# Session-conditioned GELU MLP residual, then masked state-space long convolution

A Trainium2 kernel in raw Bass, and a series of changes to it. Each change is traced through the code, then its result is given.

Stage 1 takes 64 batch pairs in eight steps of eight: the scalar and pool engines write the scaled fp16 high parts of `xt` into `xs`, the vector engine writes the low parts, the tensor engine multiplies by per-session weights, the scalar engine applies Gelu, and the vector engine adds the second matmul's result into `xt`, which goes to `x1_dram`. Meanwhile the pool, scalar and vector engines build exponential and trigonometric tables, from which the tensor engine forms the convolution kernel after five steps; its fp16 halves go to `k_dram`. Stage 2 walks 64 channels: it transposes each channel, splits it, convolves it with Toeplitz tiles read from `k_dram`, unscales it and merges it under a length mask. The order is kept by counting semaphores, with eight slots of `xt`, four of `xs` and four of `toep`.

## The inputs

The reference program's inputs, by name, type and shape:

~~~text
x: float32 [128, 64, 1024]
itok_B_0_7: int32 [128]
itok_B_2182_4065: int32 [128]
itok_B_78_3631: int32 [128]
_lenS: int32 [128]
L0_cond_W_sess: float32 [8, 64, 128]
L0_cond_b_sess: float32 [8, 128]
L0_cond_W2: float32 [128, 64]
L0_cond_b2: float32 [64]
L1_cond_log_dt: float32 [64]
L1_cond_C: float32 [64, 64, 2]
L1_cond_log_A_real: float32 [64, 64]
L1_cond_A_imag: float32 [64, 64]
L1_cond_D: float32 [64]
~~~

## The kernel

This version passes the check below.

~~~python
import math
from contextlib import ExitStack
import concourse.bass as bass
from concourse import mybir
ALU = mybir.AluOpType
ACT = mybir.ActivationFunctionType
AX_X = mybir.AxisListType.X
F32 = mybir.dt.float32
F16 = mybir.dt.float16
I32 = mybir.dt.int32
P = 128
SCALE = 256.0
UNSCALE = 1.0 / (SCALE * SCALE)
MAGIC = 12582912.0
TWO_PI_PARTS = (6.28125, 0.0019353071795864769)
LN2_PARTS = (0.693359375, -2.12194440054691e-04)
PI_BELOW = 3.1415925
def build_cond_residual(
    nc: bass.Bass,
    x: bass.AP,
    session_ids: bass.AP,
    seq_lens: bass.AP,
    conv_lens: bass.AP,
    channel_counts: bass.AP,
    W_sess: bass.AP,
    b_sess: bass.AP,
    W2: bass.AP,
    b2: bass.AP,
    log_dt: bass.AP,
    C: bass.AP,
    log_A_real: bass.AP,
    A_imag: bass.AP,
    D: bass.AP,
    out: bass.AP,
):
    B, H, T = x.shape
    S, _, HID = W_sess.shape
    N = A_imag.shape[1]
    assert B == P and HID == P and 2 * H == P and 2 * N == P
    HALF = T // 2
    PAIRS = B // 2
    NB = T // P
    TA = TB = 32
    LOW, HIGH = 4, 8
    TIMES = 2 * (LOW + HIGH)
    assert TA * TB == T and HALF == 512 and LOW * HIGH == TA == TB
    KROW = T + P
    x1_dram = nc.dram_tensor("x1_scratch", (H, B, T), F32).ap()
    k_scratch = nc.dram_tensor("k_halves", (2, H, KROW), F16)
    k_dram = k_scratch.ap()
    NX = 8
    NS = 4
    NT = 4
    AHEAD = 2
    with ExitStack() as ctx:
        def sb(name, shape, dt):
            return ctx.enter_context(nc.sbuf_tensor(name, shape, dt))
        def sem(name):
            return ctx.enter_context(nc.semaphore(name))
        psum = ctx.enter_context(nc.psum_tensor("psum", [P, 8, HALF], F32))
        ident = sb("ident", [P, P], F32)
        iota_t = sb("iota_t", [P, T], F32)
        chan_of_part = sb("chan_of_part", [P, 1], F32)
        part_index = sb("part_index", [P, 1], F32)
        sid_i = sb("sid_i", [P, B], I32)
        cnt_i = sb("cnt_i", [P, B], I32)
        seq_i = sb("seq_i", [P, B], I32)
        len_i = sb("len_i", [P, 1], I32)
        sid_f = sb("sid_f", [P, B], F32)
        cnt_f = sb("cnt_f", [P, B], F32)
        seq_f = sb("seq_f", [P, B], F32)
        seq_pair = sb("seq_pair", [P, PAIRS], F32)
        len_f = sb("len_f", [P, 1], F32)
        live = sb("live", [P, B], F32)
        w_offset_f = sb("w_offset_f", [1, B], F32)
        w_offset = sb("w_offset", [1, B], I32)
        channel_scale = sb("channel_scale", [P, PAIRS], F32)
        scale_now = sb("scale_now", [P, NX], F32)
        onehot = sb("onehot", [S, B], F32)
        bs_sb = sb("bs_sb", [S, HID], F32)
        bias_all = sb("bias_all", [P, B], F32)
        w2_sb = sb("w2_sb", [P, H], F32)
        b2_col = sb("b2_col", [P, 1], F32)
        seq_min = sb("seq_min", [1, 2], F32)
        seq_min_i = sb("seq_min_i", [1, 1], I32)
        ws_raw = sb("ws_raw", [P, S, HID], F32)
        w_tab = sb("w_tab", [P, S, 2, HID], F16)
        zeros16 = sb("zeros16", [H, P], F16)
        par = sb("par", [H, 4 * N], F32)
        par2 = sb("par2", [H, 4, 2, N], F32)
        parT = sb("parT", [P, 4, H], F32)
        ex = sb("ex", [P, 2, H], F32)
        small = sb("small", [P, 28, H], F32)
        expo = sb("expo", [P, 4, H], F32)
        times = sb("times", [P, TIMES], F32)
        tab_im = sb("tab_im", [P, H, TIMES], F32)
        tab_re = sb("tab_re", [P, H, TIMES], F32)
        tab_c = sb("tab_c", [P, H, TIMES], F32)
        tab_k = sb("tab_k", [P, H, TIMES], F32)
        low = sb("low", [P, 4, H, LOW], F32)
        gmat = sb("gmat", [P, H, TA], F32)
        emat = sb("emat", [P, H, TB], F32)
        outer = sb("outer", [P, H, TA], F32)
        is_top = sb("is_top", [P, 1], F32)
        is_bottom = sb("is_bottom", [P, 1], F32)
        k_hi = sb("k_hi", [TA, H, TB], F16)
        k_lo = sb("k_lo", [TA, H, TB], F16)
        d_all = sb("d_all", [TA, H], F32)
        is_last = sb("is_last", [TA, 1], F32)
        d_last = sb("d_last", [TA, H], F32)
        xt = sb("xt", [P, NX, T], F32)
        xs = sb("xs", [P, NS, 2, T], F16)
        hid = sb("hid", [P, 2, 2, T], F32)
        tmp = sb("tmp", [P, T], F32)
        toep = sb("toep", [P, NT, 2, T], F16)
        u_hi = sb("u_hi", [P, 2, NB, P], F16)
        u_lo = sb("u_lo", [P, 2, NB, P], F16)
        ys = sb("ys", [P, 2, T], F32)
        s_ids = sem("s_ids")
        s_par = sem("s_par")
        s_wraw = sem("s_wraw")
        s_small = sem("s_small")
        s_iota = sem("s_iota")
        s_ident0 = sem("s_ident0")
        s_ident = sem("s_ident")
        s_chain = sem("s_chain")
        s_onehot = sem("s_onehot")
        s_biasmm = sem("s_biasmm")
        s_bias = sem("s_bias")
        s_zeros = sem("s_zeros")
        s_offset = sem("s_offset")
        s_scale = sem("s_scale")
        s_wsplit = sem("s_wsplit")
        s_par2 = sem("s_par2")
        s_parT = sem("s_parT")
        s_tables = sem("s_tables")
        s_abs2 = sem("s_abs2")
        s_re = sem("s_re")
        s_inv = sem("s_inv")
        s_pool = sem("s_pool")
        s_parC = sem("s_parC")
        s_trig = sem("s_trig")
        s_gmat = sem("s_gmat")
        s_kmm = sem("s_kmm")
        s_ksplit = sem("s_ksplit")
        s_kstored = sem("s_kstored")
        x_loaded = [sem(f"x_loaded{n}") for n in range(NX)]
        x1_stored = [sem(f"x1_stored{n}") for n in range(NX)]
        scale_copied = sem("scale_copied")
        hi_by_act = [sem(f"hi_by_act{j}") for j in range(2)]
        hi_by_pool = sem("hi_by_pool")
        x_split = sem("x_split")
        h_ready = sem("h_ready")
        gelu_done = sem("gelu_done")
        o_ready = sem("o_ready")
        x1_ready = sem("x1_ready")
        t_loaded = [sem(f"t_loaded{n}") for n in range(NT)]
        c_loaded = [sem(f"c_loaded{n}") for n in range(NX)]
        out_stored = [sem(f"out_stored{n}") for n in range(NX)]
        turned = sem("turned")
        u_hi_done = sem("u_hi_done")
        u_split = sem("u_split")
        conv_done = sem("conv_done")
        y_scaled = sem("y_scaled")
        out_ready = sem("out_ready")
        mask_ready = sem("mask_ready")
        act_passed = sem("act_passed")
        pool_passed = sem("pool_passed")
        dve_passed = sem("dve_passed")
        tmp_done = sem("tmp_done")
        def hid_banks(j):
            return psum[:, 2 * j:2 * j + 2, :]
        def mlp_banks(s):
            return psum[:, 4 + 2 * (s % 2):6 + 2 * (s % 2), :]
        def flat(banks):
            return banks.rearrange("p a n -> p (a n)")
        def turn_bank(q):
            return psum[:, q, :]
        def y_banks(h):
            return psum[:, 2 + 2 * (h % 2):4 + 2 * (h % 2), :].rearrange("p a n -> p (a n)")
        mask = psum[:, 6:8, :].rearrange("p a n -> p (a n)")
        small_col = {}
        def sm(name):
            if name not in small_col:
                small_col[name] = len(small_col)
            return small[:, small_col[name], :]
        kpsum = psum[0:TA, 4:8, :].rearrange("p a n -> p (a n)").rearrange("p (h b) -> p h b", b=TB)
        STEPS = PAIRS // NX
        K_STEP = 5
        RECIPROCAL_STEP = 2
        POOL_TURN = 4
        POOL_PAIR = POOL_TURN * NX
        CSTEPS = H // NX
        block = ctx.enter_context(nc.Block())
        @block.sync
        def _(sp):
            for j in range(2):
                sp.dma_start(ws_raw[j * H:(j + 1) * H, :, :], W_sess.rearrange("s c d -> c s d")).then_inc(s_wraw, 16)
            def load_x(p, slot):
                sp.dma_start(xt[:, slot, :], x[bass.ds(2 * p, 2)].rearrange("b c t -> (b c) t")).then_inc(x_loaded[slot], 16)
            def store_x1(p, slot):
                for j in range(2):
                    sp.dma_start(x1_dram[:, bass.ds(2 * p + j, 1), :].rearrange("c b t -> (c b) t"),
                                 xt[j * H:(j + 1) * H, slot, :]).then_inc(x1_stored[slot], 16)
            def stage1_step(i, first, last):
                for s in range(NX):
                    p = i * NX + s
                    sp.wait_ge(x1_ready, p + 1)
                    store_x1(p, s)
                    if not (last and s > 0):
                        nxt = (s + NX - 1) % NX
                        if not (first and s == 0):
                            sp.wait_ge(x1_stored[nxt], 32 * (i + (1 if s > 0 else 0)))
                            load_x(p + NX - 1, nxt)
            def store_kernel():
                sp.wait_ge(s_zeros, 1)
                sp.wait_ge(s_ksplit, 2)
                for half, src in enumerate((k_hi, k_lo)):
                    sp.dma_start(k_dram[half, :, 0:T].rearrange("h (a b) -> a h b", b=TB), src[:]).then_inc(s_kstored, 16)
                    sp.dma_start(k_dram[half, :, T:KROW], zeros16[:]).then_inc(s_kstored, 16)
            for s in range(NX):
                load_x(s, s)
            stage1_step(0, True, False)
            with sp.Fori(1, K_STEP + 1) as i:
                stage1_step(i, False, False)
            store_kernel()
            with sp.Fori(K_STEP + 1, STEPS - 1) as i:
                stage1_step(i, False, False)
            stage1_step(STEPS - 1, False, True)
            def load_toeplitz(h, slot):
                row = k_dram[:, bass.ds(h, 1), :]
                sp.dma_start(toep[:, slot % NT, :, :], bass.AP(k_scratch, row.offset, [[1, P], [H * KROW, 2], [1, T]])
                             ).then_inc(t_loaded[slot % NT], 16)
            def load_channel(h, slot):
                sp.dma_start(xt[:, slot, :], x1_dram[bass.ds(h, 1)].rearrange("a b t -> (a b) t")).then_inc(c_loaded[slot], 16)
            def store_out(h, slot):
                sp.dma_start(out[:, bass.ds(h, 1), :].rearrange("b a t -> (b a) t"), xt[:, slot, :]).then_inc(out_stored[slot], 16)
            def stage2_step(i, first, last):
                for s in range(NX):
                    h = i * NX + s
                    sp.wait_ge(out_ready, h + 1)
                    store_out(h, s)
                    if not (last and s > 0) and not (first and s == 0):
                        nxt = (s + NX - 1) % NX
                        sp.wait_ge(out_stored[nxt], 16 * (i + (1 if s > 0 else 0)))
                        load_channel(h + NX - 1, nxt)
                    if not (last and s + NT >= NX):
                        load_toeplitz(h + NT, s)
            sp.wait_ge(s_kstored, 64)
            for s in range(NT):
                load_toeplitz(s, s)
            for s in range(NX):
                sp.wait_ge(x1_stored[s], 32 * STEPS)
            for s in range(NX):
                load_channel(s, s)
            stage2_step(0, True, False)
            with sp.Fori(1, CSTEPS - 1) as i:
                stage2_step(i, False, False)
            stage2_step(CSTEPS - 1, False, True)
            for s in range(NX):
                sp.wait_ge(out_stored[s], 16 * CSTEPS)
        @block.gpsimd
        def _(pool):
            nc.gpsimd.iota(iota_t[:], pattern=[[1, T]], base=0, channel_multiplier=0,
                           allow_small_or_imprecise_dtypes=True).then_inc(s_iota, 1)
            at = 0
            for unit in (1, TB):
                for step_, n in ((unit, LOW), (unit * LOW, HIGH)):
                    nc.gpsimd.iota(times[:, at:at + n], pattern=[[-step_, n]], base=step_ * (n - 1), channel_multiplier=0,
                                   allow_small_or_imprecise_dtypes=True).then_inc(s_iota, 1)
                    at += n
            nc.gpsimd.iota(part_index[:], pattern=[[0, 1]], base=0, channel_multiplier=1,
                           allow_small_or_imprecise_dtypes=True).then_inc(s_iota, 1)
            nc.gpsimd.memset(ident[:], 0.0).then_inc(s_ident0, 1)
            pool.wait_ge(s_ident0, 1)
            nc.gpsimd.affine_select(out=ident[:], in_=ident[:], compare_op=ALU.not_equal, fill=1.0, base=0,
                                    pattern=[[-1, P]], channel_multiplier=1).then_inc(s_ident, 1)
            done = [0]
            def link(ins):
                done[0] += 1
                ins.then_inc(s_pool, 1)
                pool.wait_ge(s_pool, done[0])
            mul = lambda o, a, b: nc.gpsimd.tensor_tensor(o, a, b, ALU.mult)
            add = lambda o, a, b: nc.gpsimd.tensor_tensor(o, a, b, ALU.add)
            sub = lambda o, a, b: nc.gpsimd.tensor_tensor(o, a, b, ALU.subtract)
            line = lambda o, a, m, c: nc.gpsimd.tensor_scalar(o, a, m, c, ALU.mult, ALU.add)
            shifted = lambda o, a, c, m: nc.gpsimd.tensor_scalar(o, a, c, m, ALU.add, ALU.mult)
            scaled = lambda o, a, m: nc.gpsimd.tensor_scalar(o, a, m, 1.0, ALU.mult, ALU.mult)
            pool.wait_ge(s_parC, 1)
            pool.wait_ge(s_par, 64)
            link(scaled(ex[:, 1, :], parT[:, 0, :], 1.0))
            v = ex[:]
            k = expo[:, 0:2, :]
            acc = expo[:, 2:4, :]
            link(line(k, v, 1.0 / math.log(2.0), MAGIC))
            link(shifted(k, k, -MAGIC, 1.0))
            for part in LN2_PARTS:
                link(scaled(acc, k, -part))
                link(add(v, v, acc))
            link(line(acc, v, 1.0 / math.factorial(7), 1.0 / math.factorial(6)))
            for n in range(5, -1, -1):
                link(mul(acc, acc, v))
                link(shifted(acc, acc, 1.0 / math.factorial(n), 1.0))
            link(shifted(v.bitcast(I32), k, 127.0, float(1 << 23)))
            link(mul(ex[:], acc, v))
            dt, rate = ex[:, 0, :], ex[:, 1, :]
            a_im, c_re, c_im = parT[:, 1, :], parT[:, 2, :], parT[:, 3, :]
            mul(sm("im"), a_im, dt)
            scaled(sm("a_re"), rate, -1.0)
            mul(sm("aim2"), a_im, a_im)
            link(mul(sm("abs2"), rate, rate))
            add(sm("abs2"), sm("abs2"), sm("aim2")).then_inc(s_abs2, 1)
            mul(sm("re"), sm("a_re"), dt).then_inc(s_re, 1)
            pool.wait_ge(s_re, 1)
            def over_times(v):
                return (v.unsqueeze(2).to_broadcast([P, H, TIMES]), times[:].unsqueeze(1).to_broadcast([P, H, TIMES]))
            mul(tab_re[:], *over_times(sm("re")))
            link(mul(tab_im[:], *over_times(sm("im"))))
            link(line(tab_k[:], tab_im[:], 1.0 / (2.0 * math.pi), MAGIC))
            link(nc.gpsimd.tensor_scalar(tab_k[:], tab_k[:], -MAGIC, -TWO_PI_PARTS[0], ALU.add, ALU.mult))
            link(add(tab_im[:], tab_im[:], tab_k[:]))
            link(nc.gpsimd.tensor_scalar(tab_k[:], tab_k[:], TWO_PI_PARTS[1] / TWO_PI_PARTS[0], 1.0, ALU.mult, ALU.mult))
            link(add(tab_im[:], tab_im[:], tab_k[:]))
            nc.gpsimd.tensor_scalar(tab_im[:], tab_im[:], PI_BELOW, -PI_BELOW, ALU.min, ALU.max).then_inc(s_tables, 1)
            pool.wait_ge(s_trig, 6)
            link(mul(tab_c[:], tab_c[:], tab_c[:]))
            mul(tab_im[:], tab_im[:], tab_re[:])
            link(line(tab_c[:], tab_c[:], -2.0, 1.0))
            link(mul(tab_c[:], tab_c[:], tab_re[:]))
            b_low, b_high, a_low, a_high = (slice(0, LOW), slice(LOW, LOW + HIGH), slice(LOW + HIGH, 2 * LOW + HIGH),
                                            slice(2 * LOW + HIGH, TIMES))
            u, v, w, z = (low[:, k] for k in range(4))
            def over_high(dst, high):
                shape = [P, H, HIGH, LOW]
                spread_low = lambda t: t.unsqueeze(2).to_broadcast(shape)
                spread_high = lambda t: t[:, :, high].unsqueeze(3).to_broadcast(shape)
                split = lambda t: t.rearrange("p h (x y) -> p h x y", y=LOW)
                mul(split(dst), spread_low(u), spread_high(tab_c))
                link(mul(split(outer[:]), spread_low(v), spread_high(tab_im)))
                return add(dst, dst, outer[:])
            scaled(u, tab_c[:, :, b_low], is_top[:, 0:1])
            scaled(w, tab_im[:, :, b_low], is_bottom[:, 0:1])
            scaled(v, tab_c[:, :, b_low], is_bottom[:, 0:1])
            link(scaled(z, tab_im[:, :, b_low], is_top[:, 0:1]))
            add(u, u, w)
            link(sub(v, v, z))
            link(over_high(emat[:], b_high))
            pool.wait_ge(s_inv, 1)
            mul(sm("em1"), sm("inv_t"), sm("t_step"))
            link(mul(sm("sin2"), sm("sin_half"), sm("sin_half")))
            line(sm("cos"), sm("sin2"), -2.0, 1.0)
            link(line(sm("exp"), sm("em1"), 2.0, 1.0))
            mul(sm("er"), sm("em1"), sm("cos"))
            link(mul(sm("ei"), sm("exp"), sm("sin")))
            sub(sm("er"), sm("er"), sm("sin2"))
            link(scaled(sm("ei"), sm("ei"), 0.5))
            scaled(sm("inv"), sm("inv"), 4.0)
            mul(sm("zr"), sm("er"), sm("a_re"))
            mul(sm("zr2"), sm("ei"), a_im)
            mul(sm("zi"), sm("ei"), sm("a_re"))
            link(mul(sm("zi2"), sm("er"), a_im))
            add(sm("zr"), sm("zr"), sm("zr2"))
            link(sub(sm("zi"), sm("zi"), sm("zi2")))
            mul(sm("zr"), sm("zr"), sm("inv"))
            link(mul(sm("zi"), sm("zi"), sm("inv")))
            mul(sm("er"), c_re, sm("zr"))
            mul(sm("zr2"), c_im, sm("zi"))
            mul(sm("ei"), c_re, sm("zi"))
            link(mul(sm("zi2"), c_im, sm("zr")))
            sub(sm("er"), sm("er"), sm("zr2"))
            link(add(sm("ei"), sm("ei"), sm("zi2")))
            negated = lambda o, a, m: nc.gpsimd.tensor_scalar(o, a, m, -1.0, ALU.mult, ALU.mult)
            scaled(sm("p_top"), sm("er"), is_top[:, 0:1])
            negated(sm("q_top"), sm("ei"), is_top[:, 0:1])
            negated(sm("gp"), sm("ei"), is_bottom[:, 0:1])
            link(negated(sm("gq"), sm("er"), is_bottom[:, 0:1]))
            add(sm("gp"), sm("gp"), sm("p_top"))
            link(add(sm("gq"), sm("gq"), sm("q_top")))
            per_mode = lambda t: sm(t).unsqueeze(2).to_broadcast([P, H, LOW])
            mul(u, tab_c[:, :, a_low], per_mode("gp"))
            mul(w, tab_im[:, :, a_low], per_mode("gq"))
            mul(v, tab_c[:, :, a_low], per_mode("gq"))
            link(mul(z, tab_im[:, :, a_low], per_mode("gp")))
            add(u, u, w)
            link(sub(v, v, z))
            over_high(gmat[:], a_high).then_inc(s_gmat, 1)
            pool.wait_ge(s_gmat, 1)
            def copy_scales(i):
                nc.gpsimd.tensor_copy(scale_now[:], channel_scale[:, bass.ds(i * NX, NX)]).then_inc(scale_copied, 1)
            def split_hi(i, s):
                p = i * NX + s
                pool.wait_ge(x_loaded[s], 16 * (i + 1))
                pool.wait_ge(h_ready, 2 * (p - NS) + 2)
                if s == 0:
                    pool.wait_ge(scale_copied, i - POOL_TURN + 1)
                pool.sem_inc(pool_passed, 1)
                nc.gpsimd.tensor_scalar(xs[H:P, s % NS, 1, :], xt[H:P, s, :], scale_now[H:P, s:s + 1], 1.0,
                                        ALU.mult, ALU.mult).then_inc(hi_by_pool, 1)
            def step(i, first):
                if not first:
                    pool.wait_ge(hi_by_pool, NX * i - POOL_PAIR)
                copy_scales(i)
                for s in range(NX):
                    split_hi(i, s)
            step(POOL_TURN, True)
            with pool.Fori(POOL_TURN + 1, STEPS) as i:
                step(i, False)
        @block.scalar
        def _(act):
            for ap, src in ((sid_i, session_ids), (cnt_i, channel_counts), (seq_i, seq_lens)):
                act.dma_start(ap[:], src.partition_broadcast(P)).then_inc(s_ids, 16)
            act.dma_start(len_i[:], conv_lens.rearrange("(b a) -> b a", a=1)).then_inc(s_ids, 16)
            for ap, src in ((par[:, 0:N], log_A_real), (par[:, N:2 * N], A_imag),
                            (par[:, 2 * N:4 * N], C.rearrange("h n z -> h (n z)")), (ex[:, 0, :], log_dt.partition_broadcast(P))):
                act.dma_start(ap, src).then_inc(s_par, 16)
            act.dma_start(bs_sb[:], b_sess).then_inc(s_small, 16)
            act.dma_start(w2_sb[:], W2).then_inc(s_small, 16)
            for j in range(2):
                act.dma_start(b2_col[j * H:(j + 1) * H, :], b2.rearrange("(s a) -> s a", a=1)).then_inc(s_small, 16)
            act.dma_start(d_all[:], D.partition_broadcast(TA)).then_inc(s_small, 16)
            def split_hi(i, s, j, first):
                p = i * NX + s
                q = slice(j * H, (j + 1) * H)
                act.wait_ge(x_loaded[s], 16 * (i + 1))
                if not (first and s < NS):
                    act.wait_ge(h_ready, 2 * (p - NS) + 2)
                act.sem_inc(act_passed, 1)
                nc.scalar.activation(xs[q, s % NS, j, :], xt[q, s, :], ACT.Copy,
                                     scale=channel_scale[q, bass.ds(p, 1)]).then_inc(hi_by_act[j], 1)
            def step(i, first, last):
                for s in range(NX):
                    p = i * NX + s
                    for j in range(2):
                        act.wait_ge(h_ready, 2 * p + j + 1)
                        if j == 0 and not (first and s < 2):
                            act.wait_ge(o_ready, p - 1)
                        act.sem_inc(act_passed, 1)
                        nc.scalar.activation(hid[:, s % 2, j, :], flat(hid_banks(j)), ACT.Gelu,
                                             bias=bias_all[:, bass.ds(2 * p + j, 1)],
                                             scale=UNSCALE).then_inc(gelu_done, 1)
                        over, slot = divmod(s + AHEAD + 1, NX)
                        static = isinstance(i, int)
                        if not (last and over) and (j == 0 or static and p + AHEAD + 1 < POOL_PAIR):
                            split_hi(i + over, slot, j, first and not over)
            act.wait_ge(s_scale, 1)
            for s in range(AHEAD + 1):
                for j in range(2):
                    split_hi(0, s, j, True)
            act.wait_ge(s_bias, 1)
            step(0, True, False)
            step(1, False, False)
            act.wait_ge(s_re, 1)
            nc.scalar.activation(sm("t_step"), sm("re"), ACT.Tanh, scale=0.5).then_inc(s_trig, 1)
            act.wait_ge(s_tables, 1)
            nc.scalar.activation(tab_re[:], tab_re[:], ACT.Exp).then_inc(s_trig, 1)
            one = LOW - 2
            nc.scalar.activation(sm("sin_half"), tab_im[:, :, one], ACT.Sin, scale=0.5).then_inc(s_trig, 1)
            nc.scalar.activation(sm("sin"), tab_im[:, :, one], ACT.Sin).then_inc(s_trig, 1)
            nc.scalar.activation(tab_c[:], tab_im[:], ACT.Sin, scale=0.5).then_inc(s_trig, 1)
            act.wait_ge(s_trig, 5)
            nc.scalar.activation(tab_im[:], tab_im[:], ACT.Sin).then_inc(s_trig, 1)
            for i in range(2, POOL_TURN):
                step(i, False, False)
            with act.Fori(POOL_TURN, STEPS - 1) as i:
                step(i, False, False)
            step(STEPS - 1, False, True)
            def split_hi(i, s, first):
                h = i * NX + s
                for q in range(2):
                    act.wait_ge(turned, 2 * h + q + 1)
                    if q == 0 and not (first and s < 2):
                        act.wait_ge(conv_done, h - 1)
                    nc.scalar.activation(u_hi[:, s % 2, q * (NB // 2):(q + 1) * (NB // 2), :].rearrange("p k b -> p (k b)"),
                                         turn_bank(q), ACT.Copy, scale=SCALE).then_inc(u_hi_done, 1)
            def unscale(h, s, first):
                act.wait_ge(conv_done, h + 1)
                if not (first and s < 2):
                    act.wait_ge(out_ready, h - 1)
                y = y_banks(s)
                nc.scalar.activation(ys[:, s % 2, :], bass.AP(y.tensor, y.offset + T - 1, [y.ap[0], [-1, T]]), ACT.Copy, scale=UNSCALE).then_inc(y_scaled, 1)
            def step2(i, first, last):
                for s in range(NX):
                    if s < NX - 1:
                        split_hi(i, s + 1, first)
                    elif not last:
                        split_hi(i + 1, 0, False)
                    unscale(i * NX + s, s, first)
            split_hi(0, 0, True)
            step2(0, True, False)
            with act.Fori(1, CSTEPS - 1) as i:
                step2(i, False, False)
            step2(CSTEPS - 1, False, True)
        @block.vector
        def _(dve):
            chain = [0]
            def link(ins):
                chain[0] += 1
                ins.then_inc(s_chain, 1)
                dve.wait_ge(s_chain, chain[0])
            V = nc.vector
            V.memset(zeros16[:], 0.0).then_inc(s_zeros, 1)
            dve.wait_ge(s_par, 64)
            c_parts = par[:, 2 * N:4 * N].rearrange("h (n z) -> h n z", z=2)
            for k, v in enumerate((par[:, 0:N], par[:, N:2 * N], c_parts[:, :, 0], c_parts[:, :, 1])):
                ins = V.tensor_copy(par2[:, k], v.unsqueeze(1).to_broadcast([H, 2, N]))
            ins.then_inc(s_par2, 1)
            dve.wait_ge(s_iota, 6)
            V.tensor_scalar(is_bottom[:], part_index[:], float(N), None, ALU.is_ge)
            V.tensor_scalar(is_top[:], part_index[:], float(N), None, ALU.is_lt)
            V.tensor_scalar(is_last[:], part_index[0:TA, :], float(TA - 1), None, ALU.is_equal)
            dve.wait_ge(s_parT, 1)
            V.tensor_copy(parT[:], psum[:, 6, 0:4 * H].rearrange("p (k h) -> p k h", k=4)).then_inc(s_parC, 1)
            dve.wait_ge(s_ids, 64)
            V.tensor_copy(chan_of_part[0:H, :], part_index[0:H, :])
            V.tensor_scalar(chan_of_part[H:P, :], part_index[H:P, :], float(-H), None, ALU.add)
            V.tensor_copy(sid_f[:], sid_i[:])
            V.tensor_copy(cnt_f[:], cnt_i[:])
            V.tensor_copy(len_f[:], len_i[:])
            link(V.tensor_copy(seq_f[:], seq_i[:]))
            for j in range(2):
                q = slice(j * H, (j + 1) * H)
                V.tensor_copy(seq_pair[q, :], seq_f[q, :].rearrange("p (n j) -> p n j", j=2)[:, :, j])
            link(V.tensor_reduce(seq_min[:, 0:1], seq_f[0:1, :], AX_X, ALU.min))
            link(V.tensor_copy(seq_min_i[:], seq_min[:, 0:1]))
            V.tensor_scalar(onehot[:], sid_f[0:S, :], part_index[0:S, 0:1], None, ALU.is_equal).then_inc(s_onehot, 1)
            V.tensor_scalar(w_offset_f[:], sid_f[0:1, :], float(S - 1), 0.0, ALU.min, ALU.max)
            link(V.tensor_scalar(live[:], cnt_f[:], chan_of_part[:, 0:1], SCALE, ALU.is_gt, ALU.mult))
            V.tensor_scalar(w_offset[:], w_offset_f[:], 2.0 * HID, None, ALU.mult).then_inc(s_offset, 1)
            for j in range(2):
                q = slice(j * H, (j + 1) * H)
                ins = V.tensor_copy(channel_scale[q, :], live[q, :].rearrange("p (n j) -> p n j", j=2)[:, :, j])
            ins.then_inc(s_scale, 1)
            dve.wait_ge(s_wraw, 32)
            link(V.tensor_scalar(w_tab[:, :, 0, :], ws_raw[:], SCALE, None, ALU.mult))
            V.scalar_tensor_tensor(out=w_tab[:, :, 1, :], in0=ws_raw[:], scalar=SCALE, in1=w_tab[:, :, 0, :],
                                   op0=ALU.mult, op1=ALU.subtract).then_inc(s_wsplit, 1)
            dve.wait_ge(s_biasmm, 1)
            V.tensor_copy(bias_all[:], psum[:, 7, 0:B]).then_inc(s_bias, 1)
            def reciprocals():
                dve.wait_ge(s_abs2, 1)
                dve.wait_ge(s_trig, 1)
                link(V.tensor_scalar(sm("one_minus_t"), sm("t_step"), -1.0, 1.0, ALU.mult, ALU.add))
                V.reciprocal(sm("inv"), sm("abs2"))
                V.reciprocal(sm("inv_t"), sm("one_minus_t")).then_inc(s_inv, 1)
            def split_kernel():
                dve.wait_ge(s_small, 80)
                link(V.tensor_scalar(d_last[:], d_all[:], 1.0, is_last[:, 0:1], ALU.add, ALU.mult))
                dve.wait_ge(s_kmm, 1)
                link(V.tensor_tensor(kpsum[:, :, TB - 1], kpsum[:, :, TB - 1], d_last[:], ALU.add))
                V.tensor_scalar(k_hi[:], kpsum, SCALE, None, ALU.mult).then_inc(s_ksplit, 1)
                dve.wait_ge(s_ksplit, 1)
                V.scalar_tensor_tensor(out=k_lo[:].rearrange("p h b -> p (h b)"), in0=kpsum.rearrange("p h b -> p (h b)"),
                                       scalar=SCALE, in1=k_hi[:].rearrange("p h b -> p (h b)"),
                                       op0=ALU.mult, op1=ALU.subtract).then_inc(s_ksplit, 1)
            def split_lo(i, s, by_pool):
                p = i * NX + s
                for j in range(2):
                    q = slice(j * H, (j + 1) * H)
                    other = slice((1 - j) * H, (2 - j) * H)
                    if j == 1 and by_pool:
                        dve.wait_ge(hi_by_pool, p - POOL_PAIR + 1)
                    else:
                        dve.wait_ge(hi_by_act[j], p + 1)
                    V.scalar_tensor_tensor(out=xs[other, s % NS, j, :], in0=xt[q, s, :],
                                           scalar=channel_scale[q, bass.ds(p, 1)],
                                           in1=xs[q, s % NS, j, :], op0=ALU.mult, op1=ALU.subtract).then_inc(x_split, 1)
            def add_mlp(i, s, masked):
                p = i * NX + s
                dve.wait_ge(o_ready, p + 1)
                if not masked:
                    V.scalar_tensor_tensor(out=xt[:, s, :], in0=flat(mlp_banks(s)), scalar=b2_col[:, 0:1],
                                           in1=xt[:, s, :], op0=ALU.add, op1=ALU.add).then_inc(x1_ready, 1)
                    return
                V.tensor_scalar(tmp[:], flat(mlp_banks(s)), b2_col[:, 0:1], None, ALU.add).then_inc(tmp_done, 1)
                dve.wait_ge(tmp_done, 2 * p + 1)
                V.scalar_tensor_tensor(out=tmp[:], in0=iota_t[:], scalar=seq_pair[:, bass.ds(p, 1)],
                                       in1=tmp[:], op0=ALU.is_lt, op1=ALU.mult).then_inc(tmp_done, 1)
                dve.wait_ge(tmp_done, 2 * p + 2)
                V.tensor_tensor(xt[:, s, :], xt[:, s, :], tmp[:], ALU.add).then_inc(x1_ready, 1)
            def step(i, last, masked):
                for s in range(NX):
                    over, slot = divmod(s + AHEAD, NX)
                    if not (last and over):
                        split_lo(i + over, slot, not isinstance(i, int) or i + over >= POOL_TURN)
                    add_mlp(i, s, masked)
            def stage1(masked):
                for s in range(AHEAD):
                    split_lo(0, s, False)
                for i in range(RECIPROCAL_STEP):
                    step(i, False, masked)
                reciprocals()
                for i in range(RECIPROCAL_STEP, K_STEP):
                    step(i, False, masked)
                split_kernel()
                with dve.Fori(K_STEP, STEPS - 1) as i:
                    step(i, False, masked)
                step(STEPS - 1, True, masked)
            shortest = dve.value_load(seq_min_i[0:1, 0:1])
            before = chain[0]
            with dve.If(shortest < T):
                stage1(True)
            chain[0] = before
            with dve.Else():
                stage1(False)
            dve.wait_ge(x1_ready, PAIRS)
            V.tensor_scalar(mask, iota_t[:], len_f[:, 0:1], None, ALU.is_lt).then_inc(mask_ready, 1)
            dve.wait_ge(mask_ready, 1)
            def split_u(i, s):
                h = i * NX + s
                for q in range(2):
                    blocks = slice(q * (NB // 2), (q + 1) * (NB // 2))
                    dve.wait_ge(u_hi_done, 2 * h + q + 1)
                    V.scalar_tensor_tensor(out=u_lo[:, s % 2, blocks, :].rearrange("p k b -> p (k b)"),
                                           in0=turn_bank(q), scalar=SCALE,
                                           in1=u_hi[:, s % 2, blocks, :].rearrange("p k b -> p (k b)"),
                                           op0=ALU.mult, op1=ALU.subtract).then_inc(u_split, 1)
            def finish(h, s):
                dve.wait_ge(y_scaled, h + 1)
                dve.sem_inc(dve_passed, 1)
                V.copy_predicated(xt[:, s, :], mask.bitcast(I32), ys[:, s % 2, :]).then_inc(out_ready, 1)
            def step2(i, last):
                for s in range(NX):
                    if s < NX - 1:
                        split_u(i, s + 1)
                    elif not last:
                        split_u(i + 1, 0)
                    finish(i * NX + s, s)
            split_u(0, 0)
            with dve.Fori(0, CSTEPS - 1) as i:
                step2(i, False)
            step2(CSTEPS - 1, True)
        @block.tensor
        def _(pe):
            M = nc.tensor.matmul
            pe.wait_ge(s_par2, 1)
            pe.wait_ge(s_ident, 1)
            for k in range(4):
                ins = nc.tensor.transpose(psum[:, 6, k * H:(k + 1) * H], par2[:, k].rearrange("h a n -> h (a n)"),
                                          ident[0:H, 0:H])
            ins.then_inc(s_parT, 1)
            pe.wait_ge(s_small, 80)
            pe.wait_ge(s_onehot, 1)
            M(psum[:, 7, 0:B], bs_sb[:], onehot[:], start=True, stop=True).then_inc(s_biasmm, 1)
            w_flat = w_tab[:].rearrange("p s h d -> p (s h d)")
            def offsets(i):
                _, values = nc.values_load_multi_w_load_instructions(
                    w_offset[0:1, bass.ds(i * 2 * NX, 2 * NX)], engines=[mybir.EngineType.PE],
                    min_val=0, max_val=(S - 1) * 2 * HID,
                    skip_runtime_bounds_check_because="w_offset is clamped to the table where it is made")
                return values
            def hidden(i, s, j, first, at):
                p = i * NX + s
                pe.wait_ge(x_split, 2 * p + j + 1)
                if not (first and s == 0):
                    pe.wait_ge(gelu_done, 2 * (p - 1) + j + 1)
                for bank in range(2):
                    cols = slice(bank * HALF, (bank + 1) * HALF)
                    for half in range(2):
                        ins = M(hid_banks(j)[:, bank, :], w_flat[:, bass.ds(at[2 * s + j] + half * HID, HID)],
                                xs[:, s % NS, j, cols], start=(half == 0), stop=(half == 1))
                ins.then_inc(h_ready, 1)
            def output(p, s, first):
                pe.wait_ge(gelu_done, 2 * p + 2)
                if not first:
                    pe.wait_ge(x1_ready, p - 1)
                for bank in range(2):
                    for j in range(2):
                        ins = M(mlp_banks(s)[j * H:(j + 1) * H, bank, :], w2_sb[:],
                                hid[:, s % 2, j, bank * HALF:(bank + 1) * HALF], start=True, stop=True)
                ins.then_inc(o_ready, 1)
            def step(i, first, behind_kernel):
                at = offsets(i)
                for s in range(NX):
                    for j in range(2):
                        hidden(i, s, j, first, at)
                    if s == 1 and behind_kernel:
                        pe.wait_ge(s_ksplit, 2)
                    if not (s == 0 and (first or behind_kernel)):
                        output(i * NX + s - 1, (s - 1) % NX, first and s < 3)
            pe.wait_ge(s_offset, 1)
            pe.wait_ge(s_wsplit, 1)
            step(0, True, False)
            with pe.Fori(1, K_STEP) as i:
                step(i, False, False)
            output(K_STEP * NX - 1, NX - 1, False)
            pe.wait_ge(s_gmat, 1)
            pe.wait_ge(x1_ready, K_STEP * NX)
            for h in range(H):
                ins = M(kpsum[:, h, :], gmat[:, h, :], emat[:, h, :], start=True, stop=True)
            ins.then_inc(s_kmm, 1)
            step(K_STEP, False, True)
            with pe.Fori(K_STEP + 1, STEPS) as i:
                step(i, False, False)
            output(PAIRS - 1, NX - 1, False)
            def turn(i, s, first):
                h = i * NX + s
                pe.wait_ge(c_loaded[s], 16 * (i + 1))
                for q in range(2):
                    if not (first and s == 0):
                        pe.wait_ge(u_split, 2 * (h - 1) + q + 1)
                    for b in range(NB // 2):
                        k = q * (NB // 2) + b
                        ins = nc.tensor.transpose(turn_bank(q)[:, b * P:(b + 1) * P], xt[:, s, k * P:(k + 1) * P], ident[:])
                    ins.then_inc(turned, 1)
            def conv(i, s, first):
                h = i * NX + s
                pe.wait_ge(t_loaded[s % NT], 16 * (i * (NX // NT) + s // NT + 1))
                pe.wait_ge(u_split, 2 * h + 2)
                if not (first and s < 2):
                    pe.wait_ge(y_scaled, h - 1)
                y = y_banks(s)
                for k in range(NB):
                    for u, half in ((u_hi, 0), (u_hi, 1), (u_lo, 0)):
                        for bank in range(2):
                            begin, end = bank * HALF, min(T - k * P, (bank + 1) * HALF)
                            if begin >= end:
                                continue
                            ins = M(y[:, begin:end], u[:, s % 2, k, :], toep[:, s % NT, half, k * P + begin:k * P + end],
                                    start=(k == 0 and u is u_hi and half == 0),
                                    stop=(k == NB - 1 - bank * NB // 2 and u is u_lo))
                ins.then_inc(conv_done, 1)
            def step2(i, first, last):
                for s in range(NX):
                    if s < NX - 1:
                        turn(i, s + 1, first)
                    elif not last:
                        turn(i + 1, 0, False)
                    conv(i, s, first)
            pe.wait_ge(x1_ready, PAIRS)
            pe.wait_ge(mask_ready, 1)
            turn(0, 0, True)
            step2(0, True, False)
            with pe.Fori(1, CSTEPS - 1) as i:
                step2(i, False, False)
            step2(CSTEPS - 1, False, True)
_INS = ['x', 'itok_B_0_7', 'itok_B_2182_4065', 'itok_B_78_3631', '_lenS', 'L0_cond_W_sess', 'L0_cond_b_sess',
        'L0_cond_W2', 'L0_cond_b2', 'L1_cond_log_dt', 'L1_cond_C', 'L1_cond_log_A_real', 'L1_cond_A_imag', 'L1_cond_D']
_OUTS = [((128, 64, 1024), 'float32')]
def kernel(**inputs):
    import numpy as _np
    import concourse.bacc as _bacc
    from concourse import mybir as _mybir
    from concourse.bass_utils import run_bass_kernel_spmd as _run
    nc = _bacc.Bacc("TRN2", target_bir_lowering=False, num_devices=1)
    arrays, args = {}, []
    for name in _INS:
        a = _np.ascontiguousarray(inputs[name])
        arrays[f"in_{name}_dram"] = a
        args.append(nc.dram_tensor(f"in_{name}_dram", a.shape, _mybir.dt.from_np(a.dtype), kind="ExternalInput").ap())
    for i, (shape, dtype) in enumerate(_OUTS):
        dt = _mybir.dt.from_np(_np.dtype(dtype))
        args.append(nc.dram_tensor(f"out_{i}_dram", shape, dt, kind="ExternalOutput").ap())
    build_cond_residual(nc, *args)
    r = _run(nc, [arrays], core_ids=[0])
    got = tuple(r.results[0][f"out_{i}_dram"] for i in range(len(_OUTS)))
    return got[0]
~~~

## The check

Each version is built for the chip and then run in the instruction-level simulator with its race detector on. The run must end, and the outputs must be finite and agree with the reference within bounds. A version can fail by a data race (a PSUM bank conflict among them), a semaphore race, a deadlock, NaN or inf, wrong values, a read of memory that it has not written, or a refusal by the build. The simulator fills memory that was never written with NaN and refuses most reads of bytes that still belong to an earlier tile.

## Change 1, to the kernel above

~~~diff
--- before.py
+++ after.py
@@ -632,6 +632,9 @@
         @block.tensor
         def _(pe):
             M = nc.tensor.matmul
+            pe.wait_ge(s_small, 80)
+            pe.wait_ge(s_onehot, 1)
+            M(psum[:, 7, 0:B], bs_sb[:], onehot[:], start=True, stop=True).then_inc(s_biasmm, 1)
             pe.wait_ge(s_par2, 1)
             pe.wait_ge(s_ident, 1)
             for k in range(4):
~~~

The change puts the two waits and the bias matmul into `psum[:, 7, 0:B]` at the head of the tensor engine's stream, and leaves the later copy in place. Two things are to be checked: whether the vector engine reaches its `s_onehot` increment without needing the transposes behind `s_parT`, and whether every write of `psum[:, 7, 0:B]` is ordered against the copy into `bias_all` behind `s_biasmm`.

On the vector engine `s_onehot` is incremented by the compare that writes `onehot`. That compare stands behind `dve.wait_ge(s_parT, 1)`, the `parT` copy and `dve.wait_ge(s_ids, 64)`. The increment of `s_parT` sits on the last of the four transposes in the tensor stream, and those transposes now stand behind the new `pe.wait_ge(s_onehot, 1)`.

The five `s_small` DMAs give 80, so the tensor engine passes its first wait. It then needs `s_onehot` at 1 while the count is 0. The vector engine writes `par2`, passes `s_iota`, and needs `s_parT` at 1 while that count is 0. Each count rises only after the other's waiter has moved, so the circle is closed and the kernel cannot end.

`psum[:, 7, 0:B]` now has two writers, and `dve.wait_ge(s_biasmm, 1)` is met by the first. Nothing would order the second matmul against the copy into `bias_all`, which is a race. The deadlock is met first, because neither matmul is issued.

Verdict: it deadlocks.

Result: the version deadlocked.

~~~text
DeadlockException: Deadlock detected!
simulate(): machine quiescent with 21 timeline(s) still parked — deadlock:
  core 0 I-2123: parked on SemWait { wait: SyncWait { sync_type: semaphore, id: 116, ant_name: Some("s_parT"), wait_mode: sem_ge_imm, wait_value: Some(1), wait_reg: None }, receive_overhead_ns: 7 }
  core 0 I-2125: parked on DeviceAcquire { device: Engine { engine: DVE, component: WAIT_STAGE }, role: OTHER, parts: DeviceParts { mask: 65535, mode: 0 } }
  core 0 I-2126: parked on DeviceAcquire { device: Engine { engine: DVE, component: WAIT_STAGE }, role: OTHER, parts: DeviceParts { mask: 65535, mode: 0 } }
  core 0 I-2127: parked on DeviceAcquire { device: Engine { engine: DVE, component: WAIT_STAGE }, role: OTHER, parts: DeviceParts { mask: 65535, mode: 0 } }
[cut]
~~~

## Change 2, to the kernel above

~~~diff
--- before.py
+++ after.py
@@ -86,6 +86,7 @@
         ws_raw = sb("ws_raw", [P, S, HID], F32)
         w_tab = sb("w_tab", [P, S, 2, HID], F16)
         zeros16 = sb("zeros16", [H, P], F16)
+        warm = sb("warm", [H, 1], F32)
         par = sb("par", [H, 4 * N], F32)
         par2 = sb("par2", [H, 4, 2, N], F32)
         parT = sb("parT", [P, 4, H], F32)
@@ -194,6 +195,9 @@
         block = ctx.enter_context(nc.Block())
         @block.sync
         def _(sp):
+            for ap, src in ((sid_i, session_ids), (cnt_i, channel_counts), (seq_i, seq_lens)):
+                sp.dma_start(ap[:], src.partition_broadcast(P)).then_inc(s_ids, 16)
+            sp.dma_start(len_i[:], conv_lens.rearrange("(b a) -> b a", a=1)).then_inc(s_ids, 16)
             for j in range(2):
                 sp.dma_start(ws_raw[j * H:(j + 1) * H, :, :], W_sess.rearrange("s c d -> c s d")).then_inc(s_wraw, 16)
             def load_x(p, slot):
@@ -212,12 +216,18 @@
                         if not (first and s == 0):
                             sp.wait_ge(x1_stored[nxt], 32 * (i + (1 if s > 0 else 0)))
                             load_x(p + NX - 1, nxt)
+                    if last and 0 < s <= NT:
+                        load_toeplitz(s - 1, s - 1)
             def store_kernel():
                 sp.wait_ge(s_zeros, 1)
                 sp.wait_ge(s_ksplit, 2)
                 for half, src in enumerate((k_hi, k_lo)):
                     sp.dma_start(k_dram[half, :, 0:T].rearrange("h (a b) -> a h b", b=TB), src[:]).then_inc(s_kstored, 16)
                     sp.dma_start(k_dram[half, :, T:KROW], zeros16[:]).then_inc(s_kstored, 16)
+            def load_toeplitz(h, slot):
+                row = k_dram[:, bass.ds(h, 1), :]
+                sp.dma_start(toep[:, slot % NT, :, :], bass.AP(k_scratch, row.offset, [[1, P], [H * KROW, 2], [1, T]])
+                             ).then_inc(t_loaded[slot % NT], 16)
             for s in range(NX):
                 load_x(s, s)
             stage1_step(0, True, False)
@@ -226,11 +236,8 @@
             store_kernel()
             with sp.Fori(K_STEP + 1, STEPS - 1) as i:
                 stage1_step(i, False, False)
+            sp.wait_ge(s_kstored, 64)
             stage1_step(STEPS - 1, False, True)
-            def load_toeplitz(h, slot):
-                row = k_dram[:, bass.ds(h, 1), :]
-                sp.dma_start(toep[:, slot % NT, :, :], bass.AP(k_scratch, row.offset, [[1, P], [H * KROW, 2], [1, T]])
-                             ).then_inc(t_loaded[slot % NT], 16)
             def load_channel(h, slot):
                 sp.dma_start(xt[:, slot, :], x1_dram[bass.ds(h, 1)].rearrange("a b t -> (a b) t")).then_inc(c_loaded[slot], 16)
             def store_out(h, slot):
@@ -246,9 +253,6 @@
                         load_channel(h + NX - 1, nxt)
                     if not (last and s + NT >= NX):
                         load_toeplitz(h + NT, s)
-            sp.wait_ge(s_kstored, 64)
-            for s in range(NT):
-                load_toeplitz(s, s)
             for s in range(NX):
                 sp.wait_ge(x1_stored[s], 32 * STEPS)
             for s in range(NX):
@@ -407,13 +411,10 @@
                 step(i, False)
         @block.scalar
         def _(act):
-            for ap, src in ((sid_i, session_ids), (cnt_i, channel_counts), (seq_i, seq_lens)):
-                act.dma_start(ap[:], src.partition_broadcast(P)).then_inc(s_ids, 16)
-            act.dma_start(len_i[:], conv_lens.rearrange("(b a) -> b a", a=1)).then_inc(s_ids, 16)
+            act.dma_start(bs_sb[:], b_sess).then_inc(s_small, 16)
             for ap, src in ((par[:, 0:N], log_A_real), (par[:, N:2 * N], A_imag),
                             (par[:, 2 * N:4 * N], C.rearrange("h n z -> h (n z)")), (ex[:, 0, :], log_dt.partition_broadcast(P))):
                 act.dma_start(ap, src).then_inc(s_par, 16)
-            act.dma_start(bs_sb[:], b_sess).then_inc(s_small, 16)
             act.dma_start(w2_sb[:], W2).then_inc(s_small, 16)
             for j in range(2):
                 act.dma_start(b2_col[j * H:(j + 1) * H, :], b2.rearrange("(s a) -> s a", a=1)).then_inc(s_small, 16)
@@ -442,13 +443,14 @@
                         static = isinstance(i, int)
                         if not (last and over) and (j == 0 or static and p + AHEAD + 1 < POOL_PAIR):
                             split_hi(i + over, slot, j, first and not over)
+            act.wait_ge(s_zeros, 1)
+            nc.scalar.activation(warm[:], zeros16[:, 0:1], ACT.Gelu)
             act.wait_ge(s_scale, 1)
             for s in range(AHEAD + 1):
                 for j in range(2):
                     split_hi(0, s, j, True)
             act.wait_ge(s_bias, 1)
             step(0, True, False)
-            step(1, False, False)
             act.wait_ge(s_re, 1)
             nc.scalar.activation(sm("t_step"), sm("re"), ACT.Tanh, scale=0.5).then_inc(s_trig, 1)
             act.wait_ge(s_tables, 1)
@@ -459,7 +461,7 @@
             nc.scalar.activation(tab_c[:], tab_im[:], ACT.Sin, scale=0.5).then_inc(s_trig, 1)
             act.wait_ge(s_trig, 5)
             nc.scalar.activation(tab_im[:], tab_im[:], ACT.Sin).then_inc(s_trig, 1)
-            for i in range(2, POOL_TURN):
+            for i in range(1, POOL_TURN):
                 step(i, False, False)
             with act.Fori(POOL_TURN, STEPS - 1) as i:
                 step(i, False, False)
@@ -571,6 +573,9 @@
                     V.scalar_tensor_tensor(out=xt[:, s, :], in0=flat(mlp_banks(s)), scalar=b2_col[:, 0:1],
                                            in1=xt[:, s, :], op0=ALU.add, op1=ALU.add).then_inc(x1_ready, 1)
                     return
+                if not (isinstance(p, int) and p == 0):
+                    dve.wait_ge(x1_ready, p)
+                dve.sem_inc(dve_passed, 1)
                 V.tensor_scalar(tmp[:], flat(mlp_banks(s)), b2_col[:, 0:1], None, ALU.add).then_inc(tmp_done, 1)
                 dve.wait_ge(tmp_done, 2 * p + 1)
                 V.scalar_tensor_tensor(out=tmp[:], in0=iota_t[:], scalar=seq_pair[:, bass.ds(p, 1)],
~~~

The change moves the id loads to the sync queue, the trigonometric activations before `step(1, ...)` and the first Toeplitz loads into stage 1, and adds a warm-up Gelu and a `tmp` wait. Two things are to be checked: whether `s_re` and `s_tables` are reached without step 1's Gelus, and whether all `k_dram` stores land before the first `load_toeplitz` reads them.

`s_re` is incremented by the pool engine's `mul(sm("re"), sm("a_re"), dt)`. The waits ahead of it are `s_ident0`, `s_parC`, `s_par`, and its own `s_pool` links; `s_parC` follows the transposes, which need `s_par2` and `s_ident`. `s_tables` adds `s_re` and more links. This path holds no Gelu, so the scalar engine issues its six `s_trig` increments after step 0, then runs steps 1 to 3 once each. `reciprocals()`, after vector step 1, finds `s_trig` raised.

`store_kernel()` issues four DMAs of 16 on `s_kstored`. The Trainium skill's page "DMA: Bandwidth & Descriptors" says the full increment means the data landed, and 64 is all four in full. That wait precedes the last `stage1_step`, whose `s` from 1 to 4 load rows 0 to 3. Partition p reads elements p to p+1023, at most 1150 of the 1152 stored.

The warm-up Gelu waits for `s_zeros` before reading `zeros16`. `dve.wait_ge(x1_ready, p)` counts p adds the vector engine has already issued.

Verdict: it passes the check.

Result: the version passed the check.

## Change 3, on top of change 2

~~~diff
--- before.py
+++ after.py
@@ -188,8 +188,8 @@
         kpsum = psum[0:TA, 4:8, :].rearrange("p a n -> p (a n)").rearrange("p (h b) -> p h b", b=TB)
         STEPS = PAIRS // NX
         K_STEP = 5
-        RECIPROCAL_STEP = 2
-        POOL_TURN = 4
+        RECIPROCAL_STEP = 1
+        POOL_TURN = 3
         POOL_PAIR = POOL_TURN * NX
         CSTEPS = H // NX
         block = ctx.enter_context(nc.Block())
~~~

The change lowers `RECIPROCAL_STEP` from 2 to 1 and `POOL_TURN` from 4 to 3. Two things are to be checked: whether `reciprocals()` after one step waits only for `s_abs2` and `s_trig` increments that need no later vector work, and whether each half of `xs` is split by exactly one engine, with `hi_by_act` and `hi_by_pool` counts matching the waits in `split_lo`.

`s_abs2` comes from the pool engine behind `s_parC` and `s_par`. The first `s_trig` increment is the Tanh, behind `s_re` and scalar step 0. That step waits for `h_ready` up to 16, so for `x_split` 16; the vector engine splits pairs 0 to 9, a count of 20, before `reciprocals()`. Scalar step 0's last high split, pair 10, needs `x_loaded[2]` at 32, a reload the sync engine issues after `x1_ready` reaches 4. Vector step 0 brings `x1_ready` to 8: its last add needs `output(7)`, which needs `x_split` 18 and `gelu_done` 16. No later vector work is needed.

`POOL_PAIR` is now 24. The scalar engine splits `j == 1` while `p + AHEAD + 1 < POOL_PAIR`, pairs 0 to 23, and `j == 0` for all 64. The pool engine's steps 3 to 7 split pairs 24 to 63, 40 in all. In `split_lo`, vector step 2 with `s` of 6 has `i + over` equal to 3, so pair 24 waits for `hi_by_pool` 1; pair 23 waits for `hi_by_act[1]` 24. Pool step 3 stands behind `s_trig` 6 and `s_inv`, both raised without vector step 2. Each half has one writer and a matching count.

Verdict: it passes the check.

Result: the version passed the check.
